# Broadcasting each pair's cumulative decays through a small matmul from their bf16 parts instead of a DMA of fp32 rows

A Trainium2 kernel in raw Bass, reviewed for correctness before it was run.

## The reference

~~~python
import numpy as np
import jax
import jax.numpy as jnp
def _softmax(x, axis=-1):
    return jax.nn.softmax(x, axis=axis)
def _gelu(x):
    return jax.nn.gelu(x, approximate=True)
def _silu(x):
    return jax.nn.silu(x)
def _sigmoid(x):
    return jax.nn.sigmoid(x)
def _layernorm(x, axis=-1, eps=1e-05):
    m = jnp.mean(x, axis=axis, keepdims=True)
    v = jnp.var(x, axis=axis, keepdims=True)
    return (x - m) / jnp.sqrt(v + eps)
def _scatter_add(tgt, idx, src, axis=0):
    return tgt.at[idx].add(src)
def _segment_sum(src, seg, n):
    return jax.ops.segment_sum(src, seg, n)
kernel_name = 'mk_recurrent_d1_jaxref_r8_7e2ce8'
def setup_inputs(seed: int=0):
    np.random.seed(seed)
    _w = jnp.asarray
    def _L0_attn_setup():
        import jax, jax.numpy as jnp
        import numpy as np
        B, S, HID = (2, 256, 512)
        H, P, N, G, K = (128, 64, 128, 8, 4)
        INTER = H * P
        CONV_DIM = INTER + 2 * G * N
        CHUNK = 128
        EPS = 1e-05
        DT_MIN, DT_MAX = (0.0, 100.0)
        def _segsum(a):
            c = a.shape[-1]
            s = jnp.cumsum(a, axis=-1)
            diff = s[..., :, None] - s[..., None, :]
            mask = jnp.tril(jnp.ones((c, c), dtype=bool))
            return jnp.where(mask, diff, -jnp.inf)
        key = jax.random.key(seed)
        ks = jax.random.split(key, 4)
        proj = INTER + CONV_DIM + H
        return {'x': jax.random.normal(ks[0], (B, S, HID), jnp.float32), 'in_proj_w': jax.random.normal(ks[1], (proj, HID), jnp.float32) * 0.02, 'conv_w': jax.random.normal(ks[2], (CONV_DIM, 1, K), jnp.float32) * 0.2, 'conv_b': jnp.zeros((CONV_DIM,), jnp.float32), 'dt_bias': jnp.ones((H,), jnp.float32), 'A_log': jnp.log(jnp.arange(1, H + 1, dtype=jnp.float32)), 'D': jnp.ones((H,), jnp.float32), 'norm_w': jnp.ones((INTER,), jnp.float32), 'out_proj_w': jax.random.normal(ks[3], (HID, INTER), jnp.float32) * 0.02}
    _L0_attn_in = _L0_attn_setup()
    def _L0_ffn_setup():
        import jax, jax.numpy as jnp
        import numpy as np
        D = 512
        F = 1376
        B, S = (4, 256)
        key = jax.random.key(seed)
        k_x, k_g, k_u, k_d = jax.random.split(key, 4)
        scale = 0.02
        return {'x': jax.random.normal(k_x, (B, S, D), dtype=jnp.float32), 'W_gate': jax.random.normal(k_g, (F, D), dtype=jnp.float32) * scale, 'W_up': jax.random.normal(k_u, (F, D), dtype=jnp.float32) * scale, 'W_down': jax.random.normal(k_d, (D, F), dtype=jnp.float32) * scale}
    _L0_ffn_in = _L0_ffn_setup()
    _d = {'L0_attn_x': _L0_attn_in['x'], 'L0_attn_in_proj_w': _L0_attn_in['in_proj_w'], 'L0_attn_conv_w': _L0_attn_in['conv_w'], 'L0_attn_conv_b': _L0_attn_in['conv_b'], 'L0_attn_dt_bias': _L0_attn_in['dt_bias'], 'L0_attn_A_log': _L0_attn_in['A_log'], 'L0_attn_D': _L0_attn_in['D'], 'L0_attn_norm_w': _L0_attn_in['norm_w'], 'L0_attn_out_proj_w': _L0_attn_in['out_proj_w'], 'L0_ffn_W_gate': _L0_ffn_in['W_gate'], 'L0_ffn_W_up': _L0_ffn_in['W_up'], 'L0_ffn_W_down': _L0_ffn_in['W_down']}
    _x0 = _d['L0_attn_x']
    _d['L0_attn_x'] = jax.random.normal(jax.random.fold_in(jax.random.key(seed), 1), (1, 1024, 512), dtype=_x0.dtype)
    del _x0
    return _d
def reference(L0_attn_x, L0_attn_in_proj_w, L0_attn_conv_w, L0_attn_conv_b, L0_attn_dt_bias, L0_attn_A_log, L0_attn_D, L0_attn_norm_w, L0_attn_out_proj_w, L0_ffn_W_gate, L0_ffn_W_up, L0_ffn_W_down):
    def _L0_attn_ref(x, in_proj_w, conv_w, conv_b, dt_bias, A_log, D, norm_w, out_proj_w):
        import jax, jax.numpy as jnp
        import numpy as np
        B, S, HID = (2, 256, 512)
        H, P, N, G, K = (128, 64, 128, 8, 4)
        INTER = H * P
        CONV_DIM = INTER + 2 * G * N
        CHUNK = 128
        EPS = 1e-05
        DT_MIN, DT_MAX = (0.0, 100.0)
        def _segsum(a):
            c = a.shape[-1]
            s = jnp.cumsum(a, axis=-1)
            diff = s[..., :, None] - s[..., None, :]
            mask = jnp.tril(jnp.ones((c, c), dtype=bool))
            return jnp.where(mask, diff, -jnp.inf)
        b, s, _ = x.shape
        proj = jnp.einsum('bsd,ed->bse', x, in_proj_w)
        gate = proj[..., :INTER]
        hBC = proj[..., INTER:INTER + CONV_DIM]
        dt = proj[..., INTER + CONV_DIM:]
        xc = jnp.transpose(hBC, (0, 2, 1))
        xc = jax.lax.conv_general_dilated(xc, conv_w, (1,), [(K - 1, 0)], dimension_numbers=('NCH', 'OIH', 'NCH'), feature_group_count=CONV_DIM)
        xc = xc + conv_b[None, :, None]
        hBC = jax.nn.silu(jnp.transpose(xc, (0, 2, 1)))
        hs = hBC[..., :INTER].reshape(b, s, H, P)
        Bm = hBC[..., INTER:INTER + G * N].reshape(b, s, G, N)
        Cm = hBC[..., INTER + G * N:].reshape(b, s, G, N)
        A = -jnp.exp(A_log)
        dt = jnp.clip(jax.nn.softplus(dt + dt_bias), DT_MIN, DT_MAX)
        rep = H // G
        Bh = jnp.repeat(Bm, rep, axis=2)
        Ch = jnp.repeat(Cm, rep, axis=2)
        nc = s // CHUNK
        xch = (hs * dt[..., None]).reshape(b, nc, CHUNK, H, P)
        Bc = Bh.reshape(b, nc, CHUNK, H, N)
        Cc = Ch.reshape(b, nc, CHUNK, H, N)
        A_dt = (dt * A).reshape(b, nc, CHUNK, H).transpose(0, 3, 1, 2)
        A_cum = jnp.cumsum(A_dt, axis=-1)
        L = jnp.exp(_segsum(A_dt))
        Y_diag = jnp.einsum('bzlhn,bzshn,bhzls,bzshp->bzlhp', Cc, Bc, L, xch)
        decay_states = jnp.exp(A_cum[..., -1:] - A_cum)
        states = jnp.einsum('bzlhn,bhzl,bzlhp->bzhpn', Bc, decay_states, xch)
        states_p = jnp.concatenate([jnp.zeros_like(states[:, :1]), states], axis=1)
        A_last = jnp.pad(A_cum[..., -1], ((0, 0), (0, 0), (1, 0)))
        decay_chunk = jnp.exp(_segsum(A_last))
        new_states = jnp.einsum('bhzc,bchpn->bzhpn', decay_chunk, states_p)
        prev = new_states[:, :-1]
        Y_off = jnp.einsum('bzlhn,bzhpn,bhzl->bzlhp', Cc, prev, jnp.exp(A_cum))
        Y = (Y_diag + Y_off).reshape(b, s, H, P) + hs * D[None, None, :, None]
        y = Y.reshape(b, s, INTER)
        g = y * jax.nn.silu(gate)
        gg = g.reshape(b, s, G, INTER // G)
        var = jnp.mean(gg * gg, axis=-1, keepdims=True)
        gg = gg * jax.lax.rsqrt(var + EPS)
        out = gg.reshape(b, s, INTER) * norm_w
        return jnp.einsum('bsi,oi->bso', out, out_proj_w)
    def _L0_ffn_ref(x, W_gate, W_up, W_down):
        import jax, jax.numpy as jnp
        import numpy as np
        D = 512
        F = 1376
        B, S = (4, 256)
        out_shape = x.shape[:-1] + (W_down.shape[0],)
        xt = x.reshape(-1, x.shape[-1])
        up = xt @ W_up.T
        gate = jax.nn.silu(xt @ W_gate.T)
        y = gate * up @ W_down.T
        return y.reshape(out_shape)
    x = L0_attn_x
    xn = _layernorm(x, axis=-1)
    s = _L0_attn_ref(xn, L0_attn_in_proj_w, L0_attn_conv_w, L0_attn_conv_b, L0_attn_dt_bias, L0_attn_A_log, L0_attn_D, L0_attn_norm_w, L0_attn_out_proj_w)
    g = _silu(_L0_ffn_ref(xn, L0_ffn_W_gate, L0_ffn_W_up, L0_ffn_W_down))
    x = x + s * g
    return x
_drawn_inputs = setup_inputs
def setup_inputs(seed=0):
    import zlib
    import numpy as np
    out = dict(_drawn_inputs(seed))
    spreads = {'L0_attn_conv_b': (0.0, 0.1),
     'L0_attn_dt_bias': (1.0, 0.6),
     'L0_attn_D': (1.0, 0.6),
     'L0_attn_norm_w': (1.0, 0.6)}
    factors = {'L0_attn_A_log': 8.0}
    for name, (base, spread) in spreads.items():
        noise = np.random.default_rng([zlib.crc32(name.encode()), seed]).standard_normal(out[name].shape)
        drawn = base * np.exp(spread * noise) if base else spread * noise
        out[name] = jnp.asarray(drawn.astype(out[name].dtype))
    for name, factor in factors.items():
        out[name] = (out[name] * factor).astype(out[name].dtype)
    return out
~~~

## The kernel before

This version passed the check below.

Parts that the change does not touch are left out, as marked.

~~~python
from contextlib import ExitStack
import concourse.bass as bass
from concourse import mybir
F32 = mybir.dt.float32
F32R = mybir.dt.float32r
BF16 = mybir.dt.bfloat16
ALU = mybir.AluOpType
ACT = mybir.ActivationFunctionType
AX = mybir.AxisListType
P = 128
S, HID = 1024, 512
H, HP, N, G, K = 128, 64, 128, 8, 4
INTER = H * HP
F = 1376
KT = HID // P
ST = S // P
PAIRS = INTER // P
GP = PAIRS // G
HALF = GP // 2
FT = (F + P - 1) // P
ITEMS = 1 + G * (GP + 1) + FT - 1
CONVS = 1 + G * (GP + 1)
EPS = 1e-5
BASE = 16
def fused_layer(nc, x, w_first, w_second, w_dt, w_out, conv_first, conv_c, d_skip, norm_w, dt_bias, a_log, out):
    with ExitStack() as ctx:
        def sb(name, shape, dt=F32):
            return ctx.enter_context(nc.sbuf_tensor(name, shape, dt))
        def sem(name):
            return ctx.enter_context(nc.semaphore(name))
        cum_dram = nc.dram_tensor("cum_parts", [H, 3, S], BF16, kind="Internal").ap()
        neg_dram = nc.dram_tensor("neg_cum_parts", [H, 3, S], BF16, kind="Internal").ap()
        cum_f32_dram = nc.dram_tensor("cum", [H, S], F32, kind="Internal").ap()
        decay_dram = nc.dram_tensor("chunk_decays", [H, ST], F32, kind="Internal").ap()
        xn_hi = sb("xn_hi", [P, KT, S], F32R)
        xn_lo = sb("xn_lo", [P, KT, S], F32R)
        g_hi = sb("g_hi", [P, HALF, S], F32R)
        g_lo = sb("g_lo", [P, HALF, S], F32R)
        wo_hi = sb("wo_hi", [P, HALF, HID], F32R)
        wo_lo = sb("wo_lo", [P, HALF, HID], F32R)
        wo_raw = sb("wo_raw", [P, HID])
        part = sb("part", [P, ST, HID])
# ... lines 43 to 53 left out
        xdt = sb("xdt", [P, ST, P])
        xdec = sb("xdec", [P, ST, P])
        e_cum = sb("e_cum", [P, S])
        m = sb("m", [P, 4, 512])
        y = sb("y", [P, S])
        sq = sb("sq", [P, S])
        state = sb("state", [P, ST, P])
        cum_rhs = sb("cum_rhs", [27, 2, S], BF16)
        cum_lhs = sb("cum_lhs", [27, 2, P], BF16)
        ident = sb("ident", [P, P])
        causal = sb("causal", [P, P])
        dt_t = sb("dt_t", [P, ST, H])
        dd_t = sb("dd_t", [P, ST, H])
        decay = sb("decay", [P, H * ST])
        cv1 = sb("cv1", [P, CONVS * 5])
        cv2 = sb("cv2", [P, G * 5])
        nw = sb("nw", [P, 1 + PAIRS])
        dsk = sb("dsk", [P, PAIRS])
        hp = sb("hp", [P, 4])
        st6 = sb("st6", [P, ST, 6])
        mv = sb("mv", [P, ST, 2])
# ... lines 75 to 78 left out
        PS = [ctx.enter_context(nc.psum_tensor(f"ps{i}", [P, S], F32)) for i in range(4)]
# ... lines 80 to 86 left out
            "consts", "rows_set", "stat", "powed", "normed", "lnT", "xh_done", "xl_done"))
        dt_hi, dt_lo, dt_mm, pa, pv, dtT, dt_out, params, filled, started = (sem(n) for n in (
            "dt_hi", "dt_lo", "dt_mm", "pro_act", "pro_dve", "dtT", "dt_out", "params", "filled", "started"))
        names = {
            "act": ["first_hi", "second_hi", "wo_scaled", "wo_hi_s", "tap1", "tap2", "tanh1", "tanh2", "bs_out",
                    "e_exp", "d_held", "d_exp", "tanh_gate", "squared", "g_hi_s", "ff_tanh", "ff_hi"],
            "dve": ["cb_out", "conv1", "conv2", "silu1", "silu2", "gate_s", "m_s", "x_s", "st_s", "op_out",
                    "op_acc", "y1_s", "y2_s", "sum_s", "var_s", "ff_gate", "ff_h", "ff_lo", "dn_out"],
            "pool": ["first_lo", "second_lo", "wo_lo_s", "g_lo_s", "m_late", "y3_s", "y4_s", "sq_add", "rstd_s"],
            "pe": ["first_mm", "second_mm", "bT_mm", "cb_mm", "hsT_mm", "d_mm", "st_mm", "y_mm",
                   "off_mm", "var_mm", "out_mm", "dn_mm"],
        }
        q = {n: sem(n) for ns in names.values() for n in ns}
        fin_t, fin_g, fin_o, fin_x = (sem(n) for n in ("fin_t", "fin_g", "fin_o", "fin_x"))
        def begin(eng, who):
            for n in names[who]:
                eng.sem_inc(q[n], BASE)
        def passed(eng, name, count):
            if isinstance(count, int) and count <= 0:
                return
            eng.wait_ge(q[name], count + BASE)
        x_v = x.rearrange("a (t p) d -> p (a t) d", p=P)
        out_v = out.rearrange("a (t p) d -> p (a t) d", p=P)
        def halves(t, n2):
            return t[:, n2 * 512:(n2 + 1) * 512]
        def chunk(t, z):
            return t[:, z * P:(z + 1) * P]
        def x_rows(s):
            return m[:, s, :] if s < 4 else halves(hs[(s - 4) // 2], s % 2)
        def part_b(j):
            return part[:, :, :].bitcast(BF16).rearrange("p a b -> p (a b)")[:, j * S:(j + 1) * S]
        z_abs, e_z = (m[:, 2 * k:2 * k + 2, :].rearrange("p a b -> p (a b)") for k in range(2))
        xdec_w, xdt_w = (t[:, :, :].rearrange("p a b -> p (a b)") for t in (xdec, xdt))
        CLIPPED, SCANNED, PARTS_DONE, DT_DONE = 7, 9, 14, 15
        NEG_DONE = 9 + ST
        block = ctx.enter_context(nc.Block())
        @block.sync
        def _(sp):
            for k in range(4):
                sp.dma_start(acc[:, 2 * k:2 * k + 2, :], x_v[:, 2 * k:2 * k + 2, :]).then_inc(x_in[k], 16)
            sp.dma_start(wo_raw[:, :], w_dt).then_inc(wdt_in, 16)
            sp.dma_start(hp[:, 0:1], dt_bias.rearrange("(p a) -> p a", a=1)).then_inc(par_in, 16)
# ... lines 129 to 135 left out
            def load_first(n):
                passed(sp, "first_lo", n)
                sp.dma_start(raw1[:, :, :], w_first[bass.ds(n, 1)].rearrange("a p k e -> (a p) k e")).then_inc(first_in, 16)
            def load_second(n):
                passed(sp, "second_lo", n)
                sp.dma_start(raw2[:, :, :], w_second[bass.ds(n, 1)].rearrange("a p k e -> (a p) k e")).then_inc(second_in, 16)
            def load_wo(t):
                passed(sp, "wo_lo_s", t)
                sp.dma_start(wo_raw[:, :], w_out[bass.ds(t, 1)].rearrange("a p o -> (a p) o")).then_inc(wo_in, 16)
            def load_cum(t):
                passed(sp, "d_mm", 2 * t)
                heads = cum_dram[bass.ds(2 * t, 2)]
                sp.dma_start(cum_rhs[0:3, :, :], heads.rearrange("h j s -> j h s")).then_inc(cum_in, 16)
                sp.dma_start(cum_lhs[3:27, :, :], neg_dram[bass.ds(2 * t, 2)].rearrange(
                    "h j (z s) -> (j z) h s", s=P)).then_inc(cum_in, 16)
            def load_pair(t):
                passed(sp, "y2_s", t)
                for h in range(2):
                    sp.dma_start(e_cum[h * HP:(h + 1) * HP, :], cum_f32_dram[bass.ds(2 * t + h, 1)].rearrange(
                        "a s -> (a s)").partition_broadcast(HP)).then_inc(pair_in, 16)
            load_first(1)
            load_second(1)
            load_first(2)
            sp.wait_ge(pv, PARTS_DONE)
            sp.wait_ge(pa, NEG_DONE)
            pb = part[:, :, :].bitcast(BF16).rearrange("p a b -> p (a b)")
            sp.dma_start(cum_dram, pb[:, 0:3 * S].rearrange("p (a b) -> p a b", a=3)).then_inc(scratch_out, 16)
            sp.dma_start(neg_dram, pb[:, 3 * S:6 * S].rearrange("p (a b) -> p a b", a=3)).then_inc(scratch_out, 16)
            sp.dma_start(decay_dram, var[:, :]).then_inc(scratch_out, 16)
            sp.dma_start(cum_f32_dram, y[:, :]).then_inc(scratch_out, 16)
            sp.wait_ge(scratch_out, 64)
            sp.dma_start(decay[:, :], decay_dram.rearrange("h z -> (h z)").partition_broadcast(P)).then_inc(decay_in, 16)
            sp.wait_ge(rows_set, 1)
            with sp.Fori(0, G) as g:
                for i in range(GP + 1):
                    if i < GP:
                        load_cum(g * GP + i)
                        load_wo(g * GP + i)
                    load_first(g * (GP + 1) + 3 + i)
                    load_second(g * (GP + 1) + 2 + i)
                    if i < GP:
                        load_pair(g * GP + i)
            for f in range(FT):
                load_wo(PAIRS + f)
                if 2 <= f < FT - 1:
                    load_first(CONVS + f)
                if 1 <= f < FT - 1:
                    load_second(CONVS + f)
            passed(sp, "y_mm", PAIRS)
            passed(sp, "silu1", CONVS)
            for s in range(ST):
                sp.dma_start(x_rows(s), x_v[:, s, :]).then_inc(xr_in[s], 16)
            for s in range(ST):
                sp.wait_ge(fin_x, s + 1)
                sp.dma_start(out_v[:, s, :], acc[:, s, :]).then_inc(o_out, 16)
            sp.wait_ge(o_out, 16 * ST)
        @block.gpsimd
        def _(pool):
            begin(pool, "pool")
            pool.memset(ident[:, :], 0.0).then_inc(filled, 1)
            pool.memset(causal[:, :], 1.0).then_inc(filled, 1)
            pool.memset(power[:, :], -0.5).then_inc(filled, 1)
            pool.memset(cum_rhs[:, :, :], 0.0).then_inc(filled, 1)
            pool.memset(cum_lhs[:, :, :], 1.0).then_inc(consts, 1)
            pool.wait_ge(filled, 4)
            pool.affine_select(out=ident[:, :], in_=ident[:, :], compare_op=ALU.not_equal, fill=1.0, base=0,
                               pattern=[[-1, P]], channel_multiplier=1).then_inc(consts, 1)
            pool.affine_select(out=causal[:, :], in_=causal[:, :], compare_op=ALU.is_ge, fill=0.0, base=0,
                               pattern=[[1, P]], channel_multiplier=-1).then_inc(consts, 1)
            pool.wait_ge(stat, 2 * ST + 1)
            pool.tensor_tensor(rstd[:, :], var[:, :], power[:, :], ALU.pow).then_inc(powed, 1)
            rows = cum_rhs[:, :, :].rearrange("r h (z s) -> r h z s", s=P)
            for j in range(3):
                pool.wait_ge(filled, 4 + j)
                pool.affine_select(out=rows, in_=rows, compare_op=ALU.not_equal, fill=1.0, base=-3 - ST * j,
                                   pattern=[[0, 2], [-1, ST], [0, P]], channel_multiplier=1).then_inc(filled, 1)
            def split_first(n):
                passed(pool, "first_hi", n + 1)
                pool.tensor_tensor(lo1[:, :, :], raw1[:, :, :], hi1[:, :, :].bitcast(F32), ALU.subtract).then_inc(q["first_lo"], 1)
            def split_second(n):
                passed(pool, "second_hi", n + 1)
                pool.tensor_tensor(lo2[:, :, :], raw2[:, :, :], hi2[:, :, :].bitcast(F32), ALU.subtract).then_inc(q["second_lo"], 1)
            def split_wo(t, slot):
                passed(pool, "wo_hi_s", t + 1)
                pool.tensor_tensor(wo_lo[:, slot, :], wo_raw[:, :], wo_hi[:, slot, :].bitcast(F32), ALU.subtract).then_inc(q["wo_lo_s"], 1)
            def add_squares(t, i, adds):
                if i:
                    passed(pool, "squared", t + 1)
                    passed(pool, "sq_add", adds)
                    pool.tensor_tensor(sq_acc[:, :], sq_acc[:, :], sq[:, :], ALU.add).then_inc(q["sq_add"], 1)
            def low_part(t, slot):
                passed(pool, "g_hi_s", t + 1)
                pool.tensor_tensor(g_lo[:, slot, :], y[:, :], g_hi[:, slot, :].bitcast(F32), ALU.subtract).then_inc(q["g_lo_s"], 1)
            def group_rstd(gg):
                passed(pool, "var_s", gg + 1)
                passed(pool, "op_acc", ST * gg)
                pool.tensor_tensor(rstd[:, :], var[:, :], power[:, :], ALU.pow).then_inc(q["rstd_s"], 1)
            split_first(0)
            split_second(0)
            pool.memset(e_cum[:, :], 1.0).then_inc(started, 1)
            pool.wait_ge(started, 1)
            pool.memset(e_cum[:, :].rearrange("p (z s) -> p z s", s=P)[:, :, 0:1], 0.0).then_inc(started, 1)
            pool.wait_ge(filled, 7)
            pool.memset(cum_rhs[0:3, :, :], 0.0).then_inc(rows_set, 1)
            pool.wait_ge(lnT, ST)
            pool.memset(acc[:, :, :], 0.0).then_inc(started, 1)
            split_first(1)
            with pool.Fori(0, G) as g:
                with pool.If(g > 0):
                    add_squares(g * GP - 1, GP - 1, g * (GP - 1) - 1)
                    low_part(g * GP - 1, HALF - 1)
                split_second(g * (GP + 1) + 1)
# ... lines 248 to 250 left out
                for i in range(GP):
# ... lines 252 to 258 left out
                    passed(pool, "cb_out", g + 1)
                    pool.tensor_tensor(m[:, 3, :], m[:, 3, :], halves(cb, 1), ALU.mult).then_inc(q["m_late"], 1)
                    if i not in (0, HALF):
                        low_part(t - 1, (i - 1) % HALF)
                    split_first(g * (GP + 1) + 3 + i)
                    split_wo(t, i % HALF)
                    passed(pool, "y2_s", t + 1)
                    pool.tensor_tensor(y[:, P:S], y[:, P:S], sq[:, P:S], ALU.add).then_inc(q["y3_s"], 1)
                    passed(pool, "y3_s", t + 1)
                    pool.tensor_tensor(y[:, :], y[:, :], gs[:, :], ALU.mult).then_inc(q["y4_s"], 1)
            add_squares(PAIRS - 1, GP - 1, G * (GP - 1) - 1)
            low_part(PAIRS - 1, HALF - 1)
# ... lines 271 to 277 left out
            for s in range(ST):
                pool.wait_ge(xr_in[s], 16)
                pool.wait_ge(fin_o, s + 1)
                pool.tensor_tensor(acc[:, s, :], x_rows(s), acc[:, s, :], ALU.add).then_inc(fin_x, 1)
        @block.scalar
        def _(act):
# ... lines 284 to 298 left out
            def split_wo(t, slot, batch, scaled):
                act.wait_ge(wo_in, 16 * (t + 1))
                if scaled:
                    passed(act, "wo_lo_s", t)
                    act.activation(wo_raw[:, :], wo_raw[:, :], ACT.Copy, scale=nw[:, bass.ds(t + 1, 1)]).then_inc(q["wo_scaled"], 1)
                    passed(act, "wo_scaled", t + 1)
                passed(act, "out_mm", ST * batch)
                act.activation(wo_hi[:, slot, :], wo_raw[:, :], ACT.Copy).then_inc(q["wo_hi_s"], 1)
            def tap1(n, dst):
                passed(act, "first_mm", n + 1)
                act.activation(dst[:, :], P0[:, :], ACT.Identity, bias=cv1[:, bass.ds(n * 5 + 4, 1)],
                               scale=cv1[:, bass.ds(n * 5 + 3, 1)]).then_inc(q["tap1"], 1)
            def tanh1(n, src):
                passed(act, "conv1", 3 * (n + 1))
                act.activation(th[:, :], src[:, :], ACT.Tanh).then_inc(q["tanh1"], 1)
            def finish_pair(t, i, batch, adds, gg):
                passed(act, "y4_s", t + 1)
                if i:
                    passed(act, "sq_add", adds)
                    act.activation(sq[:, :], y[:, :], ACT.Square, scale=0.5).then_inc(q["squared"], 1)
                else:
                    passed(act, "var_mm", gg)
                    act.activation(sq_acc[:, :], y[:, :], ACT.Square, scale=0.5).then_inc(q["squared"], 1)
                passed(act, "out_mm", ST * batch)
                act.activation(g_hi[:, i % HALF, :], y[:, :], ACT.Copy).then_inc(q["g_hi_s"], 1)
# ... lines 324 to 326 left out
            act.wait_ge(dt_mm, 1)
            act.activation(z_abs, P1[:, :], ACT.Abs, bias=hp[:, 0:1]).then_inc(pa, 1)
            act.wait_ge(pa, 1)
            act.activation(e_z, z_abs, ACT.Exp, scale=-1.0).then_inc(pa, 1)
            act.activation(hp[:, 2:3], hp[:, 1:2], ACT.Exp).then_inc(pa, 1)
            act.wait_ge(pv, 2)
            act.activation(cb[:, :], b_t[:, :], ACT.Ln).then_inc(pa, 1)
            act.wait_ge(params, 3)
            tap1(0, hs[0])
            act.wait_ge(pa, 4)
            act.activation(xdec_w, cb[:, :], ACT.Exp, scale=-1.0).then_inc(pa, 1)
            tanh1(0, hs[0])
            split_first(1)
            act.wait_ge(pv, SCANNED)
            act.activation(var[:, :], y[:, :].rearrange("p (z s) -> p z s", s=P)[:, :, P - 1:P].rearrange(
                "p z a -> p (z a)"), ACT.Exp).then_inc(pa, 1)
            for z in range(ST):
                act.activation(chunk(gs, z), chunk(y, z), ACT.Exp, bias=y[:, z * P + P - 1:z * P + P],
                               scale=-1.0).then_inc(pa, 1)
            for j in range(3):
                act.wait_ge(pv, SCANNED + 1 + 2 * j)
                act.activation(part_b(3 + j), part_b(j), ACT.Copy, scale=-1.0).then_inc(pa, 1)
            with act.Fori(0, G) as g:
                first, second = g * (GP + 1) + 1, g * (GP + 1)
# ... lines 351 to 354 left out
                act.activation(c_t[:, :], P1[:, :], ACT.Identity, bias=cv2[:, bass.ds(g * 5 + 4, 1)],
                               scale=cv2[:, bass.ds(g * 5 + 3, 1)]).then_inc(q["tap2"], 1)
                split_second(second + 1)
                passed(act, "conv2", 3 * (g + 1))
# ... lines 359 to 366 left out
                with act.If(g < 1):
                    act.wait_ge(dtT, 1)
                    act.activation(dt_t[:, :, :].rearrange("p z h -> p (z h)"), P2[:, :], ACT.Copy).then_inc(dt_out, 1)
                    act.activation(dd_t[:, :, :].rearrange("p z h -> p (z h)"), P3[:, :], ACT.Copy).then_inc(dt_out, 1)
                passed(act, "bT_mm", g + 1)
                passed(act, "st_mm", 2 * g * GP)
                act.activation(b_s[:, :, :].rearrange("p z n -> p (z n)"), P2[:, :], ACT.Copy).then_inc(q["bs_out"], 1)
                for i in range(GP):
                    t = g * GP + i
                    n = first + 1 + i
                    def exps(half):
                        passed(act, "d_mm", 2 * t + 1 + half)
                        both = m[:, 2 * half:2 * half + 2, :].rearrange("p a b -> p (a b)")
                        act.activation(both, P3[:, :], ACT.Relu, scale=-1.0).then_inc(q["d_held"], 1)
                        passed(act, "d_held", 2 * t + 1 + half)
                        act.activation(both, both, ACT.Exp, scale=-1.0).then_inc(q["d_exp"], 1)
                    passed(act, "y_mm", t)
                    exps(0)
# ... lines 385 to 388 left out
                    passed(act, "silu1", n)
                    act.activation(th[:, :], P1[:, :], ACT.Tanh, scale=0.5).then_inc(q["tanh_gate"], 1)
                    split_second(second + 2 + i)
                    if i:
                        finish_pair(t - 1, i - 1, 2 * g + (i - 1) // HALF, g * (GP - 1) + i - 2, g)
                    exps(1)
                    nxt = hs[(i + 1) % 2]
                    passed(act, "y1_s", t)
                    tap1(n, nxt)
                    act.wait_ge(pair_in, 32 * (t + 1))
                    passed(act, "y2_s", t)
                    act.activation(e_cum[:, :], e_cum[:, :], ACT.Exp).then_inc(q["e_exp"], 1)
                    split_first(n + 1)
                    split_wo(t, i % HALF, 2 * g + i // HALF, True)
                    if i == GP - 1:
                        passed(act, "gate_s", t + 1)
                        tanh1(n, nxt)
            finish_pair(PAIRS - 1, GP - 1, 2 * G - 1, G * (GP - 1) - 1, G - 1)
            for f in range(FT):
                n = CONVS - 1 + f
                if f < FT - 1:
# ... lines 410 to 412 left out
                if f == 0:
                    passed(act, "silu1", CONVS)
                act.activation(th[:, :], PS[1 + 2 * (f % 2)][:, :], ACT.Tanh, scale=0.5).then_inc(q["ff_tanh"], 1)
                split_wo(PAIRS + f, f % HALF, 2 * G + f // HALF, False)
                if 0 < f < FT - 1:
                    split_first(n + 1)
                passed(act, "ff_h", f + 1)
                passed(act, "out_mm", ST * (2 * G + f // HALF))
                act.activation(g_hi[:, f % HALF, :], y[:, :], ACT.Copy, scale=0.5).then_inc(q["ff_hi"], 1)
            for s in range(ST):
                passed(act, "dn_out", ST * 2 + s + 1)
                if s >= 2:
                    act.wait_ge(fin_g, s - 1)
                act.activation(xdt[:, 4 * (s % 2):4 * (s % 2) + 4, :], part[:, s, :].rearrange(
                    "p (a b) -> p a b", a=4), ACT.Tanh, scale=0.5).then_inc(fin_t, 1)
        @block.vector
        def _(dve):
# ... lines 430 to 437 left out
            dve.wait_ge(stat, 2 * ST)
            dve.tensor_scalar(var[:, :], mv[:, :, 1:2].rearrange("p t a -> p (t a)"), EPS, None, ALU.add).then_inc(stat, 1)
            dve.wait_ge(dt_hi, 1)
            dve.tensor_tensor(wo_lo[:, 0, :], wo_raw[:, :], wo_hi[:, 0, :].bitcast(F32), ALU.subtract).then_inc(dt_lo, 1)
            dve.wait_ge(powed, 1)
            for s in range(ST):
                dve.tensor_scalar(acc[:, s, :], acc[:, s, :], mv[:, s, 0:1], rstd[:, s:s + 1],
                                  ALU.subtract, ALU.mult).then_inc(normed, 1)
            for s in range(ST):
                dve.wait_ge(xh_done, s + 1)
                cols = slice(s * P, (s + 1) * P)
                dve.tensor_tensor(xn_lo[:, :, cols], halves(PS[s // 2], s % 2).rearrange("p (k e) -> p k e", k=KT),
                                  xn_hi[:, :, cols].bitcast(F32), ALU.subtract).then_inc(xl_done, 1)
            dve.wait_ge(par_in, 96)
            for t in (cv1[:, :], cv2[:, :], nw[:, 1:]):
                dve.tensor_scalar(t, t, 0.5, None, ALU.mult).then_inc(params, 1)
            def tap(ps, dst, par, base, name, count, j):
                if j:
                    passed(dve, name, count + j)
                back = 3 - j
                dve.scalar_tensor_tensor(out=dst[:, back:S], in0=ps[:, 0:S - back], scalar=par[:, bass.ds(base + j, 1)],
                                         in1=dst[:, back:S], op0=ALU.mult, op1=ALU.add).then_inc(q[name], 1)
            def conv1(n, dst):
                passed(dve, "tap1", n + 1)
                for j in range(3):
                    tap(P0, dst, cv1, n * 5, "conv1", 3 * n, j)
            def silu1(n, dst):
                passed(dve, "tanh1", n + 1)
                dve.scalar_tensor_tensor(out=dst[:, :], in0=th[:, :], scalar=1.0, in1=dst[:, :], op0=ALU.add,
                                         op1=ALU.mult).then_inc(q["silu1"], 1)
            def take_out(batch, s, ps):
                passed(dve, "out_mm", ST * batch + s + 1)
                if ps is P1:
                    dve.tensor_copy(part[:, s, :], halves(ps, s % 2)).then_inc(q["op_out"], 1)
                else:
                    dve.tensor_tensor(part[:, s, :], halves(ps, s % 2), part[:, s, :], ALU.add).then_inc(q["op_out"], 1)
            def add_out(gg, s):
                passed(dve, "rstd_s", gg + 1)
                passed(dve, "op_out", ST * (2 * gg + 1) + s + 1)
                dve.scalar_tensor_tensor(out=acc[:, s, :], in0=part[:, s, :], scalar=rstd[:, s:s + 1],
                                         in1=acc[:, s, :], op0=ALU.mult, op1=ALU.add).then_inc(q["op_acc"], 1)
            def variance(gg, ps):
                passed(dve, "var_mm", gg + 1)
                dve.tensor_reduce(sums[:, :], ps[:, :].rearrange("p (s c) -> p s c", c=P), AX.X, ALU.add).then_inc(q["sum_s"], 1)
                passed(dve, "sum_s", gg + 1)
                dve.tensor_scalar(var[:, :], sums[:, :], 1.0 / (INTER // G), EPS, ALU.mult, ALU.add).then_inc(q["var_s"], 1)
            dve.wait_ge(dt_mm, 1)
            dve.wait_ge(pa, 1)
            dve.tensor_scalar(sq[:, :], P1[:, :], hp[:, 0:1], 0.0, ALU.add, ALU.max).then_inc(pv, 1)
            dve.wait_ge(pa, 2)
            dve.tensor_scalar(b_t[:, :], e_z, 1.0, None, ALU.add).then_inc(pv, 1)
            dve.wait_ge(pv, 2)
            dve.scalar_tensor_tensor(out=xdt_w, in0=b_t[:, :], scalar=-1.0, in1=e_z, op0=ALU.add,
                                     op1=ALU.subtract).then_inc(pv, 1)
            dve.wait_ge(pa, 4)
            dve.tensor_tensor(sq[:, :], sq[:, :], cb[:, :], ALU.add).then_inc(pv, 1)
            conv1(0, hs[0])
            dve.wait_ge(pa, 5)
            dve.wait_ge(pv, 4)
            dve.tensor_tensor(xdt_w, xdt_w, xdec_w, ALU.mult).then_inc(pv, 1)
            dve.wait_ge(pv, 5)
            dve.tensor_tensor(sq[:, :], sq[:, :], xdt_w, ALU.subtract).then_inc(pv, 1)
            dve.wait_ge(pv, 6)
            dve.tensor_scalar(sq[:, :], sq[:, :], 0.0, 100.0, ALU.max, ALU.min).then_inc(pv, 1)
            dve.wait_ge(pv, CLIPPED)
            dve.wait_ge(pa, 3)
            dve.tensor_scalar(hs[1][:, :], sq[:, :], hp[:, 2:3], -1.0, ALU.mult, ALU.mult).then_inc(pv, 1)
            dve.wait_ge(pv, 8)
            dve.wait_ge(started, 2)
            dve.tensor_tensor_scan(y[:, :], e_cum[:, :], hs[1][:, :], 0.0, ALU.mult, ALU.add).then_inc(pv, 1)
            dve.wait_ge(pv, SCANNED)
            rest = y
            for j in range(3):
                dve.tensor_copy(part_b(j), rest[:, :]).then_inc(pv, 1)
                if j < 2:
                    dve.wait_ge(pv, SCANNED + 1 + 2 * j)
                    left = (sq_acc, c_t)[j]
                    dve.tensor_tensor(left[:, :], rest[:, :], part_b(j), ALU.subtract).then_inc(pv, 1)
                    dve.wait_ge(pv, SCANNED + 2 + 2 * j)
                    rest = left
            dve.wait_ge(pa, 6 + ST)
            dve.tensor_tensor(gs[:, :], gs[:, :], sq[:, :], ALU.mult).then_inc(pv, 1)
            silu1(0, hs[0])
            dve.wait_ge(started, 3)
            with dve.Fori(0, G) as g:
# ... lines 523 to 527 left out
                dve.scalar_tensor_tensor(out=c_t[:, :], in0=th[:, :], scalar=1.0, in1=c_t[:, :], op0=ALU.add,
                                         op1=ALU.mult).then_inc(q["silu2"], 1)
                with dve.If(g > 0):
                    take_out(2 * g - 1, 0, P2)
# ... lines 532 to 656 left out
        def _(pe):
# ... lines 658 to 685 left out
            def first(n, dst):
                passed(pe, "first_lo", n + 1)
                project(dst, hi1, lo1).then_inc(q["first_mm"], 1)
            def second(n, dst):
                passed(pe, "second_lo", n + 1)
                project(dst, hi2, lo2).then_inc(q["second_mm"], 1)
            first(0, P0)
            pe.wait_ge(pv, 1)
            pe.wait_ge(pa, 1)
            pe.wait_ge(rows_set, 1)
            def decays(t, half):
                for h in range(2):
                    last = mm(halves(P3, h), cum_lhs[:, h, :], cum_rhs[:, h, half * 512:(half + 1) * 512],
                              start=True, stop=True)
                last.then_inc(q["d_mm"], 1)
            def own_chunk(half):
                for z in range(4 * half, 4 * half + 4):
# ... lines 703 to 706 left out
            def squares_by_step(ps):
                for s in range(ST):
                    last = pe.transpose(chunk(ps, s), chunk(sq_acc, s), ident[:, :])
                last.then_inc(q["var_mm"], 1)
            def project_out(batch, tiles, ps, name):
                for s in range(ST):
# ... lines 713 to 715 left out
                    for j, (a, b) in enumerate(((g_lo, wo_hi), (g_hi, wo_lo), (g_hi, wo_hi))):
                        for k in range(tiles):
                            last = mm(dst, a[:, k, s * P:(s + 1) * P], b[:, k, :], start=(j == 0 and k == 0),
                                      stop=(j == 2 and k == tiles - 1))
                    last.then_inc(q["out_mm"], 1)
            with pe.Fori(0, G) as g:
                n1, n2 = g * (GP + 1) + 1, g * (GP + 1)
                passed(pe, "y1_s", g * GP)
                second(n2, P1)
                passed(pe, "conv1", 3 * n1)
                first(n1, P0)
                with pe.If(g > 0):
                    passed(pe, "sq_add", g * (GP - 1))
                    passed(pe, "d_held", 2 * GP * g)
                    squares_by_step(P3)
                    passed(pe, "y2_s", g * GP)
                    passed(pe, "g_lo_s", g * GP)
                    passed(pe, "wo_lo_s", g * GP)
                    project_out(2 * g - 1, HALF, P2, "op_out")
                with pe.If(g < 1):
                    pe.wait_ge(pv, CLIPPED)
                    for z in range(ST):
                        pe.transpose(chunk(P2, z), chunk(sq, z), ident[:, :])
                    pe.wait_ge(pv, DT_DONE)
                    for z in range(ST):
                        last = pe.transpose(chunk(P3, z), chunk(gs, z), ident[:, :])
                    last.then_inc(dtT, 1)
                passed(pe, "silu1", n1 + 1)
                passed(pe, "silu2", g + 1)
                passed(pe, "var_s", g)
                pe.wait_ge(dt_out, 2)
                passed(pe, "d_held", 2 * GP * g)
                for z in range(ST):
                    last = mm(chunk(P3, z), chunk(b_t, z), chunk(c_t, z), start=True, stop=True)
                last.then_inc(q["cb_mm"], 1)
                passed(pe, "op_out", 2 * g * ST)
                for z in range(ST):
                    last = pe.transpose(chunk(P2, z), chunk(b_t, z), ident[:, :])
                last.then_inc(q["bT_mm"], 1)
                for i in range(GP):
                    t = g * GP + i
                    if i:
                        pe.wait_ge(cum_in, 32 * (t + 1))
                        passed(pe, "d_held", 2 * t)
                        decays(t, 0)
                        passed(pe, "y1_s", t)
                        second(n2 + 1 + i, P1)
                    else:
                        passed(pe, "conv2", 3 * (g + 1))
                        passed(pe, "second_lo", n2 + 2)
                        project(P1, hi2, lo2, (0,))
                        pe.wait_ge(cum_in, 32 * (t + 1))
                        passed(pe, "cb_out", g + 1)
                        decays(t, 0)
                        project(P1, hi2, lo2, (1,)).then_inc(q["second_mm"], 1)
                    passed(pe, "silu1", n1 + i) if i else passed(pe, "silu1", n1)
                    if i:
                        passed(pe, "silu1", n1 + i + 1)
                    passed(pe, "y2_s", t) if i else passed(pe, "bs_out", g + 1)
                    for z in range(ST):
                        last = pe.transpose(chunk(P2, z), chunk(hs[i % 2], z), ident[:, :])
                    last.then_inc(q["hsT_mm"], 1)
                    passed(pe, "conv1", 3 * (n1 + 1 + i))
                    passed(pe, "first_lo", n1 + 2 + i)
# ... lines 780 to 783 left out
                    for z in range(ST - 1):
                        last = mm(chunk(P2, z), b_s[:, z, :], xdec[:, z, :], start=True, stop=True)
                        if z in (ST // 2 - 1, ST - 2):
                            last.then_inc(q["st_mm"], 1)
                    project(P0, hi1, lo1, (1,)).then_inc(q["first_mm"], 1)
                    passed(pe, "gate_s", t + 1)
                    if i == HALF:
                        passed(pe, "g_lo_s", t)
                        passed(pe, "wo_lo_s", t)
                        project_out(2 * g, HALF, P1, "op_out")
                    if i == HALF:
                        passed(pe, "op_out", (2 * g + 1) * ST)
                    passed(pe, "m_s", 3 * t + 2)
                    own_chunk(0)
                    passed(pe, "m_s", 3 * t + 3)
                    passed(pe, "m_late", t + 1)
                    own_chunk(1).then_inc(q["y_mm"], 1)
                    passed(pe, "st_s", 13 * (t + 1))
                    for z in range(1, ST):
                        last = mm(chunk(P2, z), state[:, z, :], chunk(c_t, z), start=True, stop=True)
                    last.then_inc(q["off_mm"], 1)
            passed(pe, "y1_s", PAIRS)
            second(CONVS - 1, P1)
            passed(pe, "sq_add", G * (GP - 1))
            passed(pe, "d_held", 2 * PAIRS)
            squares_by_step(P3)
            passed(pe, "y2_s", PAIRS)
            passed(pe, "g_lo_s", PAIRS)
            passed(pe, "wo_lo_s", PAIRS)
            project_out(2 * G - 1, HALF, P2, "op_out")
            passed(pe, "op_out", 2 * G * ST)
            for f in range(1, FT):
                if f == 1:
                    passed(pe, "var_s", G)
# ... lines 818 to 829 left out
_INS = ["x", "w_first", "w_second", "w_dt", "w_out", "conv_first", "conv_c", "d_skip", "norm_w", "dt_bias", "a_log"]
# ... lines 831 to 863 left out
def kernel(**inputs):
# ... lines 865 to 871 left out
    for name in _INS:
        a = _np.ascontiguousarray(laid[name])
        arrays[f"in_{name}_dram"] = a
        args.append(nc.dram_tensor(f"in_{name}_dram", a.shape, _mybir.dt.from_np(a.dtype), kind="ExternalInput").ap())
    args.append(nc.dram_tensor("out_0_dram", (1, S, HID), F32, kind="ExternalOutput").ap())
# ... lines 877 to 880 left out
~~~

## The change

The kernel needs exp(cum) for the two heads of every pair, each head's row spread over 64 partitions. Instead of storing an fp32 copy of the sums in DRAM and loading it with two broadcast DMAs per pair, it loads the six rows of existing bf16 parts into `pair_rhs`. One bf16 matmul per PSUM bank against a constant 0/1 matrix `head_sel` adds the three parts and broadcasts them into `P3`. ScalarE then takes the exponential straight from PSUM into `e_cum`, which removes the fp32 scratch tensor and shortens the DMA traffic.

~~~diff
--- before.py
+++ after.py
@@ -29,9 +29,8 @@
         def sem(name):
             return ctx.enter_context(nc.semaphore(name))
         cum_dram = nc.dram_tensor("cum_parts", [H, 3, S], BF16, kind="Internal").ap()
         neg_dram = nc.dram_tensor("neg_cum_parts", [H, 3, S], BF16, kind="Internal").ap()
-        cum_f32_dram = nc.dram_tensor("cum", [H, S], F32, kind="Internal").ap()
         decay_dram = nc.dram_tensor("chunk_decays", [H, ST], F32, kind="Internal").ap()
         xn_hi = sb("xn_hi", [P, KT, S], F32R)
         xn_lo = sb("xn_lo", [P, KT, S], F32R)
         g_hi = sb("g_hi", [P, HALF, S], F32R)
@@ -59,10 +58,12 @@
         sq = sb("sq", [P, S])
         state = sb("state", [P, ST, P])
         cum_rhs = sb("cum_rhs", [27, 2, S], BF16)
         cum_lhs = sb("cum_lhs", [27, 2, P], BF16)
+        pair_rhs = sb("pair_rhs", [6, S], BF16)
         ident = sb("ident", [P, P])
         causal = sb("causal", [P, P])
+        head_sel = sb("head_sel", [6, P], BF16)
         dt_t = sb("dt_t", [P, ST, H])
         dd_t = sb("dd_t", [P, ST, H])
         decay = sb("decay", [P, H * ST])
         cv1 = sb("cv1", [P, CONVS * 5])
@@ -92,10 +93,10 @@
                     "e_exp", "d_held", "d_exp", "tanh_gate", "squared", "g_hi_s", "ff_tanh", "ff_hi"],
             "dve": ["cb_out", "conv1", "conv2", "silu1", "silu2", "gate_s", "m_s", "x_s", "st_s", "op_out",
                     "op_acc", "y1_s", "y2_s", "sum_s", "var_s", "ff_gate", "ff_h", "ff_lo", "dn_out"],
             "pool": ["first_lo", "second_lo", "wo_lo_s", "g_lo_s", "m_late", "y3_s", "y4_s", "sq_add", "rstd_s"],
-            "pe": ["first_mm", "second_mm", "bT_mm", "cb_mm", "hsT_mm", "d_mm", "st_mm", "y_mm",
-                   "off_mm", "var_mm", "out_mm", "dn_mm"],
+            "pe": ["first_mm", "second_mm", "bT_mm", "cb_mm", "hsT_mm", "e_mm", "d_mm", "st_mm", "y_mm",
+                   "off_mm", "var_mm", "out_mm"],
         }
         q = {n: sem(n) for ns in names.values() for n in ns}
         fin_t, fin_g, fin_o, fin_x = (sem(n) for n in ("fin_t", "fin_g", "fin_o", "fin_x"))
         def begin(eng, who):
@@ -115,9 +116,9 @@
             return m[:, s, :] if s < 4 else halves(hs[(s - 4) // 2], s % 2)
         def part_b(j):
             return part[:, :, :].bitcast(BF16).rearrange("p a b -> p (a b)")[:, j * S:(j + 1) * S]
         z_abs, e_z = (m[:, 2 * k:2 * k + 2, :].rearrange("p a b -> p (a b)") for k in range(2))
-        xdec_w, xdt_w = (t[:, :, :].rearrange("p a b -> p (a b)") for t in (xdec, xdt))
+        inv_w, rest_w = (t[:, :, :].rearrange("p a b -> p (a b)") for t in (xdec, xdt))
         CLIPPED, SCANNED, PARTS_DONE, DT_DONE = 7, 9, 14, 15
         NEG_DONE = 9 + ST
         block = ctx.enter_context(nc.Block())
         @block.sync
@@ -148,12 +149,10 @@
                 sp.dma_start(cum_rhs[0:3, :, :], heads.rearrange("h j s -> j h s")).then_inc(cum_in, 16)
                 sp.dma_start(cum_lhs[3:27, :, :], neg_dram[bass.ds(2 * t, 2)].rearrange(
                     "h j (z s) -> (j z) h s", s=P)).then_inc(cum_in, 16)
             def load_pair(t):
-                passed(sp, "y2_s", t)
-                for h in range(2):
-                    sp.dma_start(e_cum[h * HP:(h + 1) * HP, :], cum_f32_dram[bass.ds(2 * t + h, 1)].rearrange(
-                        "a s -> (a s)").partition_broadcast(HP)).then_inc(pair_in, 16)
+                passed(sp, "e_mm", t)
+                sp.dma_start(pair_rhs[:, :], cum_dram[bass.ds(2 * t, 2)].rearrange("h j s -> (h j) s")).then_inc(pair_in, 16)
             load_first(1)
             load_second(1)
             load_first(2)
             sp.wait_ge(pv, PARTS_DONE)
@@ -161,21 +160,19 @@
             pb = part[:, :, :].bitcast(BF16).rearrange("p a b -> p (a b)")
             sp.dma_start(cum_dram, pb[:, 0:3 * S].rearrange("p (a b) -> p a b", a=3)).then_inc(scratch_out, 16)
             sp.dma_start(neg_dram, pb[:, 3 * S:6 * S].rearrange("p (a b) -> p a b", a=3)).then_inc(scratch_out, 16)
             sp.dma_start(decay_dram, var[:, :]).then_inc(scratch_out, 16)
-            sp.dma_start(cum_f32_dram, y[:, :]).then_inc(scratch_out, 16)
-            sp.wait_ge(scratch_out, 64)
+            sp.wait_ge(scratch_out, 48)
             sp.dma_start(decay[:, :], decay_dram.rearrange("h z -> (h z)").partition_broadcast(P)).then_inc(decay_in, 16)
             sp.wait_ge(rows_set, 1)
             with sp.Fori(0, G) as g:
                 for i in range(GP + 1):
                     if i < GP:
                         load_cum(g * GP + i)
+                        load_pair(g * GP + i)
                         load_wo(g * GP + i)
                     load_first(g * (GP + 1) + 3 + i)
                     load_second(g * (GP + 1) + 2 + i)
-                    if i < GP:
-                        load_pair(g * GP + i)
             for f in range(FT):
                 load_wo(PAIRS + f)
                 if 2 <= f < FT - 1:
                     load_first(CONVS + f)
@@ -193,21 +190,27 @@
         def _(pool):
             begin(pool, "pool")
             pool.memset(ident[:, :], 0.0).then_inc(filled, 1)
             pool.memset(causal[:, :], 1.0).then_inc(filled, 1)
+            pool.memset(head_sel[:, :], 0.0).then_inc(filled, 1)
             pool.memset(power[:, :], -0.5).then_inc(filled, 1)
             pool.memset(cum_rhs[:, :, :], 0.0).then_inc(filled, 1)
             pool.memset(cum_lhs[:, :, :], 1.0).then_inc(consts, 1)
-            pool.wait_ge(filled, 4)
+            pool.wait_ge(filled, 5)
             pool.affine_select(out=ident[:, :], in_=ident[:, :], compare_op=ALU.not_equal, fill=1.0, base=0,
                                pattern=[[-1, P]], channel_multiplier=1).then_inc(consts, 1)
             pool.affine_select(out=causal[:, :], in_=causal[:, :], compare_op=ALU.is_ge, fill=0.0, base=0,
                                pattern=[[1, P]], channel_multiplier=-1).then_inc(consts, 1)
+            hsel = head_sel[:, :].rearrange("r (h p) -> r h p", h=2)
+            for j in range(3):
+                pool.wait_ge(filled, 5 + j)
+                pool.affine_select(out=hsel, in_=hsel, compare_op=ALU.not_equal, fill=1.0, base=-j,
+                                   pattern=[[-3, 2], [0, HP]], channel_multiplier=1).then_inc(filled, 1)
             pool.wait_ge(stat, 2 * ST + 1)
             pool.tensor_tensor(rstd[:, :], var[:, :], power[:, :], ALU.pow).then_inc(powed, 1)
             rows = cum_rhs[:, :, :].rearrange("r h (z s) -> r h z s", s=P)
             for j in range(3):
-                pool.wait_ge(filled, 4 + j)
+                pool.wait_ge(filled, 8 + j)
                 pool.affine_select(out=rows, in_=rows, compare_op=ALU.not_equal, fill=1.0, base=-3 - ST * j,
                                    pattern=[[0, 2], [-1, ST], [0, P]], channel_multiplier=1).then_inc(filled, 1)
             def split_first(n):
                 passed(pool, "first_hi", n + 1)
@@ -234,9 +237,9 @@
             split_second(0)
             pool.memset(e_cum[:, :], 1.0).then_inc(started, 1)
             pool.wait_ge(started, 1)
             pool.memset(e_cum[:, :].rearrange("p (z s) -> p z s", s=P)[:, :, 0:1], 0.0).then_inc(started, 1)
-            pool.wait_ge(filled, 7)
+            pool.wait_ge(filled, 11)
             pool.memset(cum_rhs[0:3, :, :], 0.0).then_inc(rows_set, 1)
             pool.wait_ge(lnT, ST)
             pool.memset(acc[:, :, :], 0.0).then_inc(started, 1)
             split_first(1)
@@ -333,9 +336,9 @@
             act.activation(cb[:, :], b_t[:, :], ACT.Ln).then_inc(pa, 1)
             act.wait_ge(params, 3)
             tap1(0, hs[0])
             act.wait_ge(pa, 4)
-            act.activation(xdec_w, cb[:, :], ACT.Exp, scale=-1.0).then_inc(pa, 1)
+            act.activation(inv_w, cb[:, :], ACT.Exp, scale=-1.0).then_inc(pa, 1)
             tanh1(0, hs[0])
             split_first(1)
             act.wait_ge(pv, SCANNED)
             act.activation(var[:, :], y[:, :].rearrange("p (z s) -> p z s", s=P)[:, :, P - 1:P].rearrange(
@@ -394,11 +397,11 @@
                     exps(1)
                     nxt = hs[(i + 1) % 2]
                     passed(act, "y1_s", t)
                     tap1(n, nxt)
-                    act.wait_ge(pair_in, 32 * (t + 1))
+                    passed(act, "e_mm", t + 1)
                     passed(act, "y2_s", t)
-                    act.activation(e_cum[:, :], e_cum[:, :], ACT.Exp).then_inc(q["e_exp"], 1)
+                    act.activation(e_cum[:, :], P3[:, :], ACT.Exp).then_inc(q["e_exp"], 1)
                     split_first(n + 1)
                     split_wo(t, i % HALF, 2 * g + i // HALF, True)
                     if i == GP - 1:
                         passed(act, "gate_s", t + 1)
@@ -486,18 +489,18 @@
             dve.tensor_scalar(sq[:, :], P1[:, :], hp[:, 0:1], 0.0, ALU.add, ALU.max).then_inc(pv, 1)
             dve.wait_ge(pa, 2)
             dve.tensor_scalar(b_t[:, :], e_z, 1.0, None, ALU.add).then_inc(pv, 1)
             dve.wait_ge(pv, 2)
-            dve.scalar_tensor_tensor(out=xdt_w, in0=b_t[:, :], scalar=-1.0, in1=e_z, op0=ALU.add,
+            dve.scalar_tensor_tensor(out=rest_w, in0=b_t[:, :], scalar=-1.0, in1=e_z, op0=ALU.add,
                                      op1=ALU.subtract).then_inc(pv, 1)
             dve.wait_ge(pa, 4)
             dve.tensor_tensor(sq[:, :], sq[:, :], cb[:, :], ALU.add).then_inc(pv, 1)
             conv1(0, hs[0])
             dve.wait_ge(pa, 5)
             dve.wait_ge(pv, 4)
-            dve.tensor_tensor(xdt_w, xdt_w, xdec_w, ALU.mult).then_inc(pv, 1)
+            dve.tensor_tensor(rest_w, rest_w, inv_w, ALU.mult).then_inc(pv, 1)
             dve.wait_ge(pv, 5)
-            dve.tensor_tensor(sq[:, :], sq[:, :], xdt_w, ALU.subtract).then_inc(pv, 1)
+            dve.tensor_tensor(sq[:, :], sq[:, :], rest_w, ALU.subtract).then_inc(pv, 1)
             dve.wait_ge(pv, 6)
             dve.tensor_scalar(sq[:, :], sq[:, :], 0.0, 100.0, ALU.max, ALU.min).then_inc(pv, 1)
             dve.wait_ge(pv, CLIPPED)
             dve.wait_ge(pa, 3)
@@ -725,9 +728,9 @@
                 passed(pe, "conv1", 3 * n1)
                 first(n1, P0)
                 with pe.If(g > 0):
                     passed(pe, "sq_add", g * (GP - 1))
-                    passed(pe, "d_held", 2 * GP * g)
+                    passed(pe, "e_exp", GP * g)
                     squares_by_step(P3)
                     passed(pe, "y2_s", g * GP)
                     passed(pe, "g_lo_s", g * GP)
                     passed(pe, "wo_lo_s", g * GP)
@@ -744,8 +747,9 @@
                 passed(pe, "silu2", g + 1)
                 passed(pe, "var_s", g)
                 pe.wait_ge(dt_out, 2)
                 passed(pe, "d_held", 2 * GP * g)
+                passed(pe, "e_exp", GP * g)
                 for z in range(ST):
                     last = mm(chunk(P3, z), chunk(b_t, z), chunk(c_t, z), start=True, stop=True)
                 last.then_inc(q["cb_mm"], 1)
                 passed(pe, "op_out", 2 * g * ST)
@@ -755,9 +759,9 @@
                 for i in range(GP):
                     t = g * GP + i
                     if i:
                         pe.wait_ge(cum_in, 32 * (t + 1))
-                        passed(pe, "d_held", 2 * t)
+                        passed(pe, "e_exp", t)
                         decays(t, 0)
                         passed(pe, "y1_s", t)
                         second(n2 + 1 + i, P1)
                     else:
@@ -790,8 +794,12 @@
                     if i == HALF:
                         passed(pe, "g_lo_s", t)
                         passed(pe, "wo_lo_s", t)
                         project_out(2 * g, HALF, P1, "op_out")
+                    pe.wait_ge(pair_in, 16 * (t + 1))
+                    passed(pe, "d_held", 2 * t + 2)
+                    mm(halves(P3, 0), head_sel[:, :], halves(pair_rhs, 0), start=True, stop=True)
+                    mm(halves(P3, 1), head_sel[:, :], halves(pair_rhs, 1), start=True, stop=True).then_inc(q["e_mm"], 1)
                     if i == HALF:
                         passed(pe, "op_out", (2 * g + 1) * ST)
                     passed(pe, "m_s", 3 * t + 2)
                     own_chunk(0)
@@ -804,9 +812,9 @@
                     last.then_inc(q["off_mm"], 1)
             passed(pe, "y1_s", PAIRS)
             second(CONVS - 1, P1)
             passed(pe, "sq_add", G * (GP - 1))
-            passed(pe, "d_held", 2 * PAIRS)
+            passed(pe, "e_exp", PAIRS)
             squares_by_step(P3)
             passed(pe, "y2_s", PAIRS)
             passed(pe, "g_lo_s", PAIRS)
             passed(pe, "wo_lo_s", PAIRS)
~~~

## The check

The check is the build for the chip, then a run in the instruction-level simulator with its race detector on. The run must end, and the outputs must be finite and agree with the reference within bounds. The ways it can end:

A. it passes
B. a data race: two accesses to the same memory (SBUF, PSUM or DRAM) that nothing orders, a PSUM bank conflict among them
C. a semaphore race: a wait that different increments can meet, or an increment or clear that is not ordered with a wait and can change what the wait sees
D. deadlock or hang: instructions wait on each other for ever, whether the build finds the cycle, the simulator stops, or the run times out
E. NaN or inf turns up in an output or on the way
F. wrong values: finite, but they differ from the reference by more than the check allows
G. a read of memory that was never written or still holds another tile's data, or an access out of bounds
H. the build refuses the kernel: no space, an operand or instruction that the hardware rules do not allow, or a check of the builder such as low-precision accumulation
I. the chip stops the program with an error

## The review, before the run

**P3, the riskiest resource.** It now has one more writer and one more reader per pair.
- PE writes `e_mm` after `passed(pe, "d_held", 2 * t + 2)`, so both Relu reads of pair t are finished.
- ACT reads after `passed(act, "e_mm", t + 1)`.
- The next writer for i ≥ 1 is `decays(t, 0)`, behind `passed(pe, "e_exp", t)`. That count means pair t-1's exponential is done.
- For i = 0, both the squares and the cb matmuls wait on `e_exp` at `GP * g`. The cb wait is repeated outside the `If`.
- After the loop, `squares_by_step(P3)` waits on `e_exp` at `PAIRS`.
- DVE's reads of P3 for cb and for the variance are covered by the unchanged `cb_out` and `var_s` waits.

No bank conflict found.

**Deadlock.** `e_exp` now depends on PE, so the cycle has to be traced.
- The PE work before `e_mm` of pair t needs `gate_s`, `d_held` 2t+2, `first_lo` and `pair_in`. At i == HALF it also needs `project_out`.
- ACT produces `tanh_gate`, pair t-1's `g_hi_s` and `exps(1)` before it waits for `e_mm`. `tap1` also comes before that wait.
- Only `split_first(n + 1)`, `split_wo(t)` and the last `tanh1` follow it. Their results are used by later PE work.
- At i == HALF, `project_out` needs DVE's `op_out`. DVE needs `e_exp` for y2, which also needs `off_mm`, later on PE. So `take_out` should already come first; the DVE body is not shown.

**SP order.** `load_pair(t)` now precedes `load_wo(t)` and the two weight loads, and waits for `e_mm` t, which belongs to pair t-1.
- That pair's PE work uses first index n1+i and second index n2+i. Both were loaded two SP iterations earlier.
- ACT's splits during pair t-1 use loads from the previous iteration.
- `load_wo(t-1)` is also already issued.

No cycle.

**pair_rhs and its semaphore.** There is one DMA per pair, +16. PE waits `16 * (t + 1)`, and the reload waits for `e_mm` t, so only one transfer is in flight. `e_mm` is in `names["pe"]`, so it receives BASE. The removed `dn_mm` appears in no shown use; `project_out` always increments `out_mm`.

**filled.** Five memsets give 5. The `head_sel` selects wait on 5, 6, 7 and reach 8. The row selects wait on 8, 9, 10 and reach 11, and the last wait is 11. `consts` still ends at 3. PE sees `head_sel` through `rows_set`, which Pool raises after the wait for 11.

**scratch_out.** Three DMAs remain and the wait is 48. `cum_dram` has therefore landed before any `load_pair`. Reuse of `part` and `var` stays ordered through `cum_in`.

**Layout.** The select value is r - 3h - j, so rows 3h..3h+2 are one for head h. `"h j s -> (h j) s"` gives row 3h+j. Output partitions 0–63 take the first head and 64–127 the second, as the old halves did. Each matmul writes 512 fp32 columns, one bank, with `start=True`.

**Numerics.** The three bf16 parts carry about 24 bits, products by 1 are exact, and accumulation is fp32. With A up to 128^8 ≈ 7e16 the sums stay finite in bf16, so zero times a part is zero. The exponent of a large negative sum is 0, as before.

**e_cum.** ACT's first write follows its wait on `SCANNED`; later ones keep `y2_s` t. The `inv_w`/`rest_w` names map to the same buffers as before.

**Space.** SBUF grows by 2048 + 256 bytes per partition. Counting 4 KiB for each unseen work buffer gives about 214 KiB before and 216 KiB after. The Trainium skill's SBUF page gives 224 KiB active on trn2, about 208 KiB with the descriptor scratch. The earlier version built, so the reservation is evidently smaller here or some unseen buffers are smaller. This budget deserves the least trust. An unseen use of an old name or count is a smaller doubt.

Chances: A 85, B 3, C 1, D 4, E 0.5, F 2, G 0.5, H 4, I 0.
Forecast: A.

## The result

The version passed the check.

## Which parts matter

Each of these was run through the same check:

- the change without its part at lines 176 to 205 (from `if i < GP:`) of the kernel before: deadlocked ("DeadlockException: Deadlock detected! / simulate(): machine quiescent with 47 timeline(s) still parked — deadlock: /   core 0 I-2026: parked on SemWait { wait: SyncWait { sync_type: semaphore, id: 144, ant_name: Some("tap1"), wait_mode: sem_ge_imm, wait_value: Some(17), wait_reg: None }, receive_overhead_ns: 7 }")

## Why

The decisive points are the order on `P3`, the counts on `filled`, and the new PE-to-ScalarE dependency. One run with a part left out bears on the second only.

**Counts on `filled`.** In the passing version five memsets raise it to 5. The three `head_sel` selects wait on 5, 6 and 7 and raise it to 8. The row selects wait on 8, 9 and 10 and raise it to 11, which `pool.wait_ge(filled, 11)` asks for.

By line count, the left-out part holds the removal of the late `load_pair`, the `head_sel` memset, the `filled` wait of 5 and the three `head_sel` selects. The later `pool.wait_ge(filled, 8 + j)` stays. Then only four memsets increment `filled` before that wait, and every other increment follows it in Pool's code. Pool stops there.

In code order Pool's `split_first(0)` stands after that wait, so `first_lo` never arrives. PE's `first(0, P0)` waits for it, ScalarE's `tap1(0, hs[0])` waits for `first_mm`, and DVE's `conv1(0, hs[0])` waits for `tap1`. The reported wait value 17 is `BASE` plus 1, which matches that wait. So the renumbered waits and the `head_sel` build must go together. That variant also kept both `load_pair` calls, but it stopped before the main loop, so it says nothing of them.

**`P3` (not tested by the left-out run).**
- The broadcast matmuls follow `passed(pe, "d_held", 2 * t + 2)`, so both Relu reads of the pair have finished. A count of `2 * t + 1` would let them overwrite `P3` before the second Relu read has finished (not run).
- ScalarE reads after `passed(act, "e_mm", t + 1)`. The increment sits on the second matmul only. That covers both, because the Trainium skill's TensorE page has matmuls complete in program order.
- The next PE write waits for `e_exp`: `passed(pe, "e_exp", t)` before `decays(t, 0)`, `passed(pe, "e_exp", GP * g)` for the squares and the cb matmuls, and `passed(pe, "e_exp", PAIRS)` after the loop. Keeping the old `d_held` count before `decays(t, 0)` would, by the printed waits, order PE against the Relu reads only and leave the exponential's read open to a race (not run). At the squares the unchanged `sq_add` wait seems to order that read already, through `squared`, `y4_s`, `y3_s` and `y2_s`, since the step behind `y2_s` uses `e_cum`; the DVE body is not printed.

**The new loop of waits.** ScalarE issues `exps(1)` and `tap1(n, nxt)` before its `e_mm` wait, so `d_held` reaches 2t+2 without it. ScalarE's `split_first` and `split_wo` for pair t come after it and feed later PE work. On SP, `load_pair(t)` waits only for pair t-1's `e_mm`, whose weights were loaded at least two SP trips earlier or before the loop. The passing run shows that no cycle closes, including through lines left out above.

**`pair_rhs`.** One DMA per pair adds 16, PE waits `16 * (t + 1)`, and the reload waits for `e_mm` at t. Only one transfer is in flight.

**Numbers.** `"h j s -> (h j) s"` puts part j of head h in row 3h+j. The selects set one where r - 3h - j is zero, over 64 columns per head, so each output partition adds its own head's three parts. The accumulation is fp32 in PSUM. The run agreed with the reference within bounds; the error itself is not shown.

The evidence does not settle which of the new `e_exp` waits are needed, nor whether the moved `load_pair` had to move.

## On a chip

Nothing shown ran on a chip. The Trainium skill's PSUM page says that two engines on one bank and quadrant at once raise an error, so the `P3` handovers still depend on the `d_held`, `e_mm` and `e_exp` waits holding under real timing. Other accesses to `P3` in the printed code rest on unchanged waits, `cb_out`, `dt_out` and `sq_add` among them; the lines left out are covered only by the simulator's race detector.

## The review in hindsight

The forecast was right. Its `filled` paragraph decided a place the left-out run confirms: "Five memsets give 5. The `head_sel` selects wait on 5, 6, 7 and reach 8." Counting that chain to 11 is what shows why the build of `head_sel` and the later waits cannot be separated. The `P3` list, which names the writer, the reader and the next writer for i ≥ 1, for i = 0 and after the loop, is the other step the pass rests on.

One real flaw is the SBUF budget. It was called the place of least trust on a tally that assumed 4 KiB for each unseen buffer and came out above the page's about 208 KiB even for the version known to build. A tally that exceeds the assumed usable size for a version known to build means that the tally or the assumed reserve is off, as the review noted, so it says little; the firm figure was the growth of 2304 bytes. The deadlock paragraph also left the step at i == HALF at "should", since the DVE body is not printed, and only the run closed it.

## What to carry to other kernels

When steps are added to a chain counted on one semaphore, recount every later wait on it. The left-out run, with renumbered waits and without the added increments, deadlocked; by the code one engine stops and the engines that wait on it follow. When a PSUM buffer gains another use in each trip, check that all its next writers (first trip, later trips, after the loop) are ordered after the new last reader as well as after the old ones. The deadlock message, as printed here, names one of 47 parked timelines, so trace back from it through each engine's code order to the wait that can never be met.
